# A change to a kernel

A Trainium2 kernel in Tile for eight cores. Each change is traced through the code before it is run; then its result is given, and at the end why.

## The inputs

From the reference program:

~~~python
kernel_name = 'mk_cond_seq_d2_seqx_r4_0ddc69'
~~~

The reference program's inputs, by name, type and shape, before any split over the cores:

~~~text
x: bfloat16 [4, 512, 256]
cond_1024: bfloat16 [4, 256]
L0_cond_ln1_w: bfloat16 [256]
L0_cond_ln1_b: bfloat16 [256]
L0_cond_ln2_w: bfloat16 [256]
L0_cond_ln2_b: bfloat16 [256]
L0_cond_wq: bfloat16 [256, 256]
L0_cond_bq: bfloat16 [256]
L0_cond_wk: bfloat16 [256, 256]
L0_cond_bk: bfloat16 [256]
L0_cond_wv: bfloat16 [256, 256]
L0_cond_bv: bfloat16 [256]
L0_cond_wo: bfloat16 [256, 256]
L0_cond_bo: bfloat16 [256]
L0_cond_wt_attn: bfloat16 [256, 512]
L0_cond_bt_attn: bfloat16 [512]
L0_cond_wt_ffn: bfloat16 [256, 512]
L0_cond_bt_ffn: bfloat16 [512]
L0_cond_w1: bfloat16 [256, 1024]
L0_cond_b1: bfloat16 [1024]
L0_cond_w2: bfloat16 [1024, 256]
L0_cond_b2: bfloat16 [256]
L1_cond_Wm: bfloat16 [256, 1536]
L1_cond_bm: bfloat16 [1536]
L1_cond_Lam_re: bfloat16 [64]
L1_cond_Lam_im: bfloat16 [64]
L1_cond_B_re: bfloat16 [64, 256]
L1_cond_B_im: bfloat16 [64, 256]
L1_cond_C_re: bfloat16 [256, 64]
L1_cond_C_im: bfloat16 [256, 64]
L1_cond_D_diag: bfloat16 [256]
L1_cond_log_step: bfloat16 [64]
L1_cond_Wc: bfloat16 [256, 512]
L1_cond_bc: bfloat16 [512]
L1_cond_W1: bfloat16 [256, 1024]
L1_cond_b1: bfloat16 [1024]
L1_cond_W2: bfloat16 [1024, 256]
L1_cond_b2: bfloat16 [256]
~~~

## The kernel

This version passes the check below.

~~~python
import contextlib
import ml_dtypes
import numpy as np
from concourse import bass, mybir
F32 = mybir.dt.float32
BF = mybir.dt.bfloat16
I32 = mybir.dt.int32
AF = mybir.ActivationFunctionType
ALU = mybir.AluOpType
AX = mybir.AxisListType
ENG = mybir.EngineType
EPS = 1e-5
MAGIC = 12582912.0
TWO_PI = float(2 * np.pi * (1 - 1e-6))
def input_shard_spec():
    return {
        "x": (("core_a", "core_b"), None, None),
        "cond_1024": (("core_a", "core_b"), None),
    }
def _consts():
    c = np.zeros((128, 450), np.float32)
    c[:, 0:128] = np.eye(128)
    for p in range(128):
        c[p, 128 + (p + 64) % 128] = 1.0
    c[0, 256:384] = 1.0
    for h in range(2):
        c[:, 384 + 32 * h:400 + 32 * h] = np.arange(1, 17)
        c[:, 400 + 32 * h:416 + 32 * h] = 16 * np.arange(16) + 256 * h
    c[0:64, 448] = 1.0
    c[64:, 448] = -1.0
    c[:, 449] = 1.0
    return c.astype(ml_dtypes.bfloat16)
def _selector():
    c = np.zeros((8, 2, 4, 128), np.float32)
    for r in range(8):
        c[r, r // 4, r % 4, :] = 1.0
    return c.reshape(8, 1024).astype(ml_dtypes.bfloat16)
def kernel(tc, ins, outs):
    nc = tc.nc
    out = outs[0]
    V, S, G, P = nc.vector, nc.scalar, nc.gpsimd, nc.tensor
    with contextlib.ExitStack() as es:
        sb = es.enter_context(tc.tile_pool(name="sb", bufs=1))
        wk2 = es.enter_context(tc.tile_pool(name="wk2", bufs=2))
        wk4 = es.enter_context(tc.tile_pool(name="wk4", bufs=4))
        PS = bass.MemoryType.PSUM
        pp = es.enter_context(tc.tile_pool(name="pp", bufs=1, space=PS))
        wkp9 = es.enter_context(tc.tile_pool(name="wkp9", bufs=12))
        es.enter_context(tc.manual_schedule())
        def T(name, shape, dtype=F32):
            return sb.tile(shape, dtype, name=name)
        def wview(key):
            return ins[key][:, :].rearrange("(t p) n -> p t n", p=128)
        def rview(key, lo=0, n=None):
            r = ins[key][:] if n is None else ins[key][lo:lo + n]
            return r.rearrange("(o n) -> o n", o=1)
        def chunks(key, lo=0, n=None):
            r = ins[key][:] if n is None else ins[key][lo:lo + n]
            return r.rearrange("(t p) -> t p", p=128)
        cst = T("cst", [128, 450], BF)
        ident = cst[:, 0:128]
        swp = cst[:, 128:256]
        e0 = cst[:, 256:384]
        sg = cst[:, 448:449]
        RC1 = T("RC1", [128, 128], BF)
        RC2 = T("RC2", [128, 128], BF)
        BP = T("BP", [128, 1280], BF)
        SEL = T("SEL", [128, 2, 512], BF)
        BC = T("BC", [128, 2, 128], BF)
        wqp = T("wqp", [128, 2, 16, 32], BF)
        wkp = T("wkp", [128, 2, 16, 32], BF)
        RC0 = T("RC0", [8, 128], BF)
        bS = [pp.tile([128, 512], F32, name=f"bS{i}") for i in range(3)]
        bT = [pp.tile([128, 512], F32, name=f"bT{i}") for i in range(4)]
        bA = pp.tile([128, 512], F32, name="bA")
        QM = T("QM", [128, 4, 256], BF)
        Ms = T("Ms", [128, 8, 128], BF)
        Vau = T("Vau", [128, 4, 16, 17], BF)
        ones1 = T("ones1", [1, 1], BF)
        mhalf = T("mhalf", [128, 2])
        mone = T("mone", [128, 1])
        ebase = T("ebase", [128, 1])
        hsel = T("hsel", [128, 2])
        V.memset(wqp[:], 0.0)
        V.memset(ones1[:], 1.0)
        V.memset(RC1[:], 0.0)
        V.memset(RC1[32:36, :].rearrange("p (j d) -> p j d", d=32)[:, :, 16:17], 1.0)
        V.memset(mhalf[:], -0.5)
        V.memset(RC2[:], 0.0)
        V.memset(wkp[:], 0.0)
        V.memset(ebase[:], float(np.e))
        V.memset(mone[:], -1.0)
        V.memset(hsel[:, 0:1], 0.0)
        V.memset(hsel[:, 1:2], 1.0)
        V.memset(BC[:], 0.0)
        V.memset(BP[:], 0.0)
        x_sb = T("x_sb", [128, 4, 256], BF)
        cond_r = T("cond_r", [1, 256], BF)
        R3 = T("R3", [3, 64], BF)
        wta = T("wta", [128, 2, 512], BF)
        wk_s = T("wk_s", [128, 2, 256], BF)
        wq_s = T("wq_s", [128, 2, 256], BF)
        wv_s = T("wv_s", [128, 2, 256], BF)
        wo_s = T("wo_s", [128, 2, 256], BF)
        wtf = T("wtf", [128, 2, 512], BF)
        Wm_s = T("Wm_s", [128, 2, 1536], BF)
        Wc_s = T("Wc_s", [128, 2, 512], BF)
        w1_s = T("w1_s", [128, 2, 1024], BF)
        w2_s = T("w2_s", [128, 8, 256], BF)
        W1_s = T("W1_s", [128, 2, 1024], BF)
        W2_s = T("W2_s", [128, 8, 256], BF)
        Bst = T("Bst", [128, 256], BF)
        Cst = T("Cst", [128, 2, 3, 64], BF)
        B2_r = T("B2_r", [1, 256], BF)
        cdram = nc.inline_tensor(_consts(), name="cst_tab")
        sdram = nc.inline_tensor(_selector(), name="sel_tab")
        D = nc.sync.dma_start
        Dg = G.dma_start
        def padded(t):
            return t.rearrange("p (j d) -> p j d", d=32)[:, :, 0:16]
        D(out=x_sb[:], in_=ins["x"][0].rearrange("(t p) d -> p t d", p=128))
        S.dma_start(out=cond_r[:], in_=ins["cond_1024"][:, :])
        D(out=cst[:], in_=cdram[:, :])
        D(out=wta[:], in_=wview("L0_cond_wt_attn"))
        Dg(out=RC0[0:4, :], in_=chunks("L0_cond_bt_attn"))
        Dg(out=RC0[4:6, :], in_=chunks("L0_cond_ln1_w"))
        Dg(out=RC0[6:8, :], in_=chunks("L0_cond_ln1_b"))
        for i, key in enumerate(("L1_cond_log_step", "L1_cond_Lam_im", "L1_cond_Lam_re")):
            D(out=R3[i:i + 1, :], in_=rview(key))
        D(out=wk_s[:], in_=wview("L0_cond_wk"))
        D(out=wq_s[:], in_=wview("L0_cond_wq"))
        D(out=padded(RC1[0:4, :]), in_=ins["L0_cond_bq"][:].rearrange("(g j d) -> g j d", g=4, j=4))
        D(out=padded(RC1[32:36, :]), in_=ins["L0_cond_bk"][:].rearrange("(g j d) -> g j d", g=4, j=4))
        D(out=BP[0:1, 0:256], in_=rview("L0_cond_bv"))
        D(out=wv_s[:], in_=wview("L0_cond_wv"))
        D(out=wtf[:], in_=wview("L0_cond_wt_ffn"))
        D(out=Wm_s[:], in_=wview("L1_cond_Wm"))
        D(out=Wc_s[:], in_=wview("L1_cond_Wc"))
        D(out=RC2[18:20, :], in_=chunks("L0_cond_ln2_w"))
        D(out=RC2[20:22, :], in_=chunks("L0_cond_ln2_b"))
        D(out=RC2[22:24, :], in_=chunks("L1_cond_D_diag"))
        D(out=BP[0:1, 768:1024], in_=rview("L1_cond_bm", 1280, 256))
        D(out=W2_s[:], in_=wview("L1_cond_W2"))
        D(out=B2_r[:], in_=rview("L1_cond_b2"))
        D(out=Bst[0:64, :], in_=ins["L1_cond_B_re"][:, :])
        D(out=Bst[64:128, :], in_=ins["L1_cond_B_im"][:, :])
        D(out=Cst[:, :, 0, :], in_=wview("L1_cond_C_re"))
        D(out=Cst[:, :, 1, :], in_=wview("L1_cond_C_im"))
        D(out=wo_s[:], in_=wview("L0_cond_wo"))
        D(out=BP[0:1, 256:512], in_=rview("L0_cond_bo"))
        D(out=w1_s[:], in_=wview("L0_cond_w1"))
        D(out=w2_s[:], in_=wview("L0_cond_w2"))
        D(out=BP[0:1, 512:768], in_=rview("L0_cond_b2"))
        D(out=W1_s[:], in_=wview("L1_cond_W1"))
        D(out=BC[0:8, 1, :], in_=chunks("L1_cond_b1"))
        half_v = V.partition_id() & 1
        G.memset(Ms[:], 0.0)
        half_g = G.partition_id() & 1
        slot = V.partition_id() & 6
        hm = T("hm", [128, 1])
        rv = T("rv", [128, 8, 2])
        evs = [T(f"ev{q}", [128, 8, 256], BF) for q in range(2)]
        yo = [T(f"yo{q}", [128, 256], BF) for q in range(2)]
        cc = es.enter_context(tc.collective(replica_groups=[list(range(8))], shared_outs=[rv[:], evs[0][:], evs[1][:]], sems=3))
        def gts(o, a, s1, op0, s2=None, op1=None, eng=None):
            eng = eng or G
            if op1 is None:
                eng.tensor_scalar(out=o, in0=a, scalar1=s1, scalar2=None, op0=op0)
            else:
                eng.tensor_scalar(out=o, in0=a, scalar1=s1, scalar2=s2, op0=op0, op1=op1)
        def gtt(o, a, b, op, eng=None):
            (eng or G).tensor_tensor(out=o, in0=a, in1=b, op=op)
        mv1 = T("mv1", [128, 4, 2])
        rs1 = T("rs1", [128, 4])
        ve1 = T("ve1", [128, 4])
        xh = T("xh", [128, 4, 256], BF)
        tT = T("tT", [128, 2], BF)
        r0 = T("r0", [128, 8])
        r1 = T("r1", [128, 36])
        wz = wqp[:].rearrange("p a b c -> p (a b c)")
        def warmup(n):
            for _ in range(n):
                P.matmul(bS[2][:], wz[:, 0:128], wz[:, 0:512], start=True, stop=True)
        S.preload_act_table_set("trig_and_small")
        warmup(5)
        for c in range(2):
            P.matmul(bA[:, c:c + 1], cond_r[0:1, c * 128:(c + 1) * 128], ones1[:], start=True, stop=True)
        S.copy(tT[:], bA[:, 0:2])
        warmup(3)
        for b in range(2):
            sts = []
            for t in (2 * b, 2 * b + 1):
                st = wk4.tile([128, 6], F32, name="st")
                V.bn_stats(out=st[:], in_=x_sb[:, t, :])
                sts.append(st)
            for t in (2 * b, 2 * b + 1):
                V.bn_aggr(out=mv1[:, t, :], in_=sts[t % 2][:])
            gts(ve1[:, 2 * b:2 * b + 2], mv1[:, 2 * b:2 * b + 2, 1], EPS, ALU.add, eng=V)
            gtt(rs1[:, 2 * b:2 * b + 2], ve1[:, 2 * b:2 * b + 2], mhalf[:, 0:2], ALU.pow)
        c1p = bT[0]
        for i in range(4):
            for k in range(2):
                P.matmul(c1p[:, i:i + 1], wta[:, k, i * 128:(i + 1) * 128], tT[:, k:k + 1], start=(k == 0), stop=(k == 1))
        P.matmul(bT[2][:, 0:8], RC0[:], cst[0:8, 0:8], start=True, stop=True)
        S.copy(r0[:], bT[2][:, 0:8])
        half_pe = P.partition_id() & 1
        lam = T("lam", [128, 3])
        for o in (0, 64):
            P.matmul(bT[1][o:o + 64, 0:3], R3[:], cst[0:3, 0:3], start=True, stop=True)
        S.copy(lam[:], bT[1][:, 0:3])
        warmup(1)
        tTb = T("tTb", [128, 2, 128], BF)
        md1 = T("md1", [128, 4])
        m1 = T("m1", [128, 4])
        tmp1 = T("tmp1", [128, 2])
        bq4 = T("bq4", [128, 4])
        bkc = r1[:, 32:36]
        dtc = T("dtc", [128, 1])
        th = T("th", [128, 1])
        ph = T("ph", [128, 2, 32])
        phr = T("phr", [128, 2, 32])
        E = T("E", [128, 2, 32])
        cs1 = E[:, :, 0]
        lr, li = lam[:, 2:3], lam[:, 1:2]
        lrc = T("lrc", [128, 1])
        it1 = T("it1", [128, 256])
        gtt(dtc[:], ebase[:], lam[:, 0:1], ALU.pow)
        gts(th[:], li, dtc[:], ALU.mult, float(1.0 / (2 * np.pi)), ALU.mult)
        gts(ph[:, 1, :], cst[:, bass.ds(half_g * 32 + 384, 32)], th[:], ALU.mult)
        gts(ph[:, 0, :], ph[:, 1, :], 0.25, ALU.add)
        gts(phr[:], ph[:], MAGIC, ALU.add, MAGIC, ALU.subtract)
        gtt(ph[:], ph[:], phr[:], ALU.subtract)
        xnT = T("xnT", [128, 2, 512], BF)
        tps_ = [[bS[0], bS[1]], [bT[2], bT[3]]]
        def xhat(b):
            for t in (2 * b, 2 * b + 1):
                V.tensor_scalar(out=xh[:, t, :], in0=x_sb[:, t, :], scalar1=mv1[:, t, 0:1], scalar2=rs1[:, t:t + 1],
                                op0=ALU.subtract, op1=ALU.mult)
                for d in range(2):
                    P.matmul(tps_[b][d][:, (t % 2) * 128:(t % 2 + 1) * 128], xh[:, t, d * 128:(d + 1) * 128], ident, start=True, stop=True)
        def xn_ev(b):
            cs_ = slice(b * 256, b * 256 + 256)
            S.activation(xnT[:, 0, cs_], tps_[b][0][:, 0:256], AF.Identity, scale=m1[:, 0:1], bias=m1[:, 2:3])
            V.tensor_scalar(out=xnT[:, 1, cs_], in0=tps_[b][1][:, 0:256], scalar1=m1[:, 1:2], scalar2=m1[:, 3:4], op0=ALU.mult, op1=ALU.add)
        warmup(1)
        S.copy(wkp[:, :, :, 0:16], wk_s[:].rearrange("p t (h d) -> p t h d", d=16))
        xhat(0)
        V.tensor_tensor(out=md1[:], in0=c1p[:, 0:4], in1=r0[:, 0:4], op=ALU.add)
        V.scalar_tensor_tensor(out=m1[:, 0:2], in0=md1[:, 2:4], scalar=1.0, in1=r0[:, 4:6], op0=ALU.add, op1=ALU.mult)
        V.scalar_tensor_tensor(out=tmp1[:], in0=md1[:, 2:4], scalar=1.0, in1=r0[:, 6:8], op0=ALU.add, op1=ALU.mult)
        V.tensor_tensor(out=m1[:, 2:4], in0=tmp1[:], in1=md1[:, 0:2], op=ALU.add)
        P.matmul(bA[:, 0:36], RC1[:], cst[:, 0:36], start=True, stop=True)
        P.matmul(bS[2][:], ident, x_sb[:, 0:2, :].rearrange("p a b -> p (a b)"), start=True, stop=True)
        xhat(1)
        xn_ev(0)
        S.copy(wqp[:, :, :, 0:16], wq_s[:].rearrange("p t (h d) -> p t h d", d=16))
        xn_ev(1)
        S.copy(r1[:], bA[:, 0:36])
        gts(bq4[:], r1[:, 0:4], 0.25, ALU.mult)
        G.memset(Vau[:, :, :, 16:17], 1.0)
        for _ in range(2):
            P.matmul(bS[2][:], ident, x_sb[:, 0:2, :].rearrange("p a b -> p (a b)"), start=True, stop=True)
        G.memset(QM[:], 0.0)
        G.memset(SEL[:], 0.0)
        Dg(out=RC2[0:4, :], in_=chunks("L0_cond_bt_ffn"))
        Dg(out=RC2[4:14, :], in_=chunks("L1_cond_bm", 0, 1280))
        Dg(out=RC2[14:18, :], in_=chunks("L1_cond_bc"))
        D(out=SEL[0:8, :, :].rearrange("p a b -> p (a b)"), in_=sdram[:, :])
        D(out=BC[0:8, 0, :], in_=chunks("L0_cond_b1"))
        QT = T("QT", [128, 4, 256], BF)
        KA = T("KA", [128, 4, 512], BF)
        QA = T("QA", [128, 8, 128], BF)
        def kproj(g, bank):
            for k in range(2):
                P.matmul(bank[:], wkp[:, k, 4 * g:4 * g + 4, :].rearrange("p h d -> p (h d)"), xnT[:, k, :], start=(k == 0), stop=(k == 1))
        def qproj(g, bank, o=0):
            for k in range(2):
                P.matmul(bank[:, o:o + 256], wqp[:, k, 4 * g:4 * g + 4, :].rearrange("p h d -> p (h d)"),
                         xnT[:, k, bass.ds(half_pe * 256, 256)], start=(k == 0), stop=(k == 1))
        def k_ev(g, bank):
            S.activation(KA[:, g, :], bank[:], AF.Identity, bias=bkc[:, g:g + 1])
        def q_ev(g, bank, o=0, act=False):
            if act:
                S.activation(QT[:, g, :], bank[:, o:o + 256], AF.Identity, scale=0.25, bias=bq4[:, g:g + 1])
                return
            V.tensor_scalar(out=QT[:, g, :], in0=bank[:, o:o + 256], scalar1=0.25, scalar2=bq4[:, g:g + 1], op0=ALU.mult, op1=ALU.add)
        def q_mask(g):
            G.tensor_copy(out=QM[64:96, g, :], in_=QT[64:96, g, :])
        def vproj(tt, bank):
            vp = bank[:].rearrange("p (i n) -> p i n", i=2)
            for i in range(2):
                t = 2 * tt + i
                P.matmul(vp[:, i, :], e0, BP[:, 0:256], start=True, stop=False)
                for k in range(2):
                    P.matmul(vp[:, i, :], xnT[:, k, t * 128:(t + 1) * 128], wv_s[:, k, :], start=False, stop=(k == 1))
        def v_ev(tt, bank):
            S.copy(Vau[:, 2 * tt:2 * tt + 2, :, 0:16], bank[:].rearrange("p (t h d) -> p t h d", t=2, d=16))
        def smm(u, j, full=False):
            if u > 7:
                return
            qt, g = u // 4, u % 4
            sbk = bS[(4 * u + j) % 3]
            if full:
                P.matmul(sbk[:], QM[:, g, qt * 128:(qt + 1) * 128], KA[:, g, :], start=True, stop=True)
            else:
                p = slice(32 * j, 32 * j + 32)
                P.matmul(sbk[:], QT[p, g, qt * 128:(qt + 1) * 128], KA[p, g, :], start=True, stop=True)
        def smax(u, j):
            if u > 7:
                return
            V.tensor_reduce(out=Ms[:, u, 32 * j + 16:32 * j + 17], in_=bS[(4 * u + j) % 3][:], axis=AX.X, op=ALU.max, negate=True)
        def aug(u):
            qt, g = u // 4, u % 4
            qa = bT[0][:, 0:128]
            P.matmul(qa, ident, QT[:, g, qt * 128:(qt + 1) * 128], start=True, stop=False)
            P.matmul(qa, Ms[:, u, :], ident, start=False, stop=True)
            S.copy(QA[:, u, :], qa)
        def sc_mm(u, js):
            g = u % 4
            for k in range(4):
                for j in js:
                    p = slice(32 * j, 32 * j + 32)
                    P.matmul(bT[j][:, k * 128:(k + 1) * 128], KA[p, g, k * 128:(k + 1) * 128], QA[p, u, :], start=True, stop=True)
        def sc_exp(u, js):
            for j in js:
                PT = wkp9.tile([128, 4, 128], BF, name="PT")
                S.activation(PT[:], bT[j][:].rearrange("p (k q) -> p k q", k=4), AF.Exp)
                pts[(u, j)] = PT
        pts = {}
        A = bA[:, 0:476].rearrange("p (h d) -> p h d", d=17)
        def av(u, js):
            g = u % 4
            for j in js:
                h = 4 * g + j
                slot_h = h if u < 4 else 16 + h if u < 7 else j
                PT = pts.pop((u, j))
                for k in range(4):
                    P.matmul(A[:, slot_h, :], PT[:, k, :], Vau[:, k, h, :], start=(k == 0), stop=(k == 3))
        def fill(n):
            for _ in range(n):
                P.matmul(bA[:, 340:476], ident, KA[:, 0, 0:136], start=True, stop=True)
        md = T("md", [128, 18])
        q1 = T("q1", [128, 18])
        m2 = T("m2", [128, 4])
        m4 = T("m4", [128, 4])
        diagG = T("diagG", [128, 2, 128], BF)
        diagD = T("diagD", [128, 2, 128], BF)
        CS = T("CS", [128, 2, 256])
        Crp = T("Crp", [128, 2, 256], BF)
        rc = T("rc", [128, 1])
        BT = T("BT", [128, 2, 256], BF)
        Wc1 = T("Wc1", [128, 256], BF)
        Wc2 = T("Wc2", [128, 256], BF)
        W2g = T("W2g", [128, 8, 256], BF)
        zl = T("zl", [128, 256])
        Pl = T("Pl", [128, 2, 256], BF)
        uT = T("uT", [128, 2, 256], BF)
        Y = [bS[2][:, 0:256], bS[1][:, 0:256]]
        def ln_a(Yt):
            st = wk4.tile([128, 6], F32, name="st")
            V.bn_stats(out=st[:], in_=Yt)
            mv = wk4.tile([128, 2], F32, name="mv")
            V.bn_aggr(out=mv[:], in_=st[:])
            rs = wk4.tile([128, 1], F32, name="rs")
            ve = wk4.tile([128, 1], F32, name="ve")
            gts(ve[:], mv[:, 1:2], EPS, ALU.add, eng=V)
            gtt(rs[:], ve[:], mhalf[:, 0:1], ALU.pow)
            return mv, rs
        def ln_c(Yt, mr, act=False):
            mv, rs = mr
            xc = wk4.tile([128, 256], BF, name="xc")
            if act:
                S.activation(xc[:], Yt, AF.Identity, scale=-1.0, bias=mv[:, 0:1])
                return xc, rs, -1.0
            V.tensor_scalar(out=xc[:], in0=Yt, scalar1=mv[:, 0:1], scalar2=None, op0=ALU.subtract)
            return xc, rs, 1.0
        def ln_b(mr):
            dg = wk4.tile([128, 128], BF, name="dg")
            V.tensor_scalar(out=dg[:], in0=ident, scalar1=mr[1][:], scalar2=mr[2], op0=ALU.mult, op1=ALU.mult)
            return mr[0], dg
        def ln_tr(xd):
            tp = [bS[0][:, 0:128], bA[:, 0:128]]
            for d in range(2):
                P.matmul(tp[d], xd[0][:, d * 128:(d + 1) * 128], xd[1][:], start=True, stop=True)
            return tp
        def fl(n, bank):
            for _ in range(n):
                P.matmul(bank[:, 0:128], ident, KA[:, 0, 0:128], start=True, stop=True)
        def tr_mm(xa, bank):
            tp = bank[:, 0:256].rearrange("p (d q) -> p d q", d=2)
            for d in range(2):
                P.matmul(tp[:, d, :], xa[:, d * 128:(d + 1) * 128], ident, start=True, stop=True)
            return tp
        def tr_ev(tp, dst, scale, bias, act):
            for d in range(2):
                if act and d == 1:
                    S.activation(dst[:, d, :], tp[d], AF.Identity, scale=scale[:, d:d + 1], bias=bias[:, d:d + 1])
                else:
                    V.tensor_scalar(out=dst[:, d, :], in0=tp[d], scalar1=scale[:, d:d + 1], scalar2=bias[:, d:d + 1],
                                    op0=ALU.mult, op1=ALU.add)
        def ffn_pre(lay, q, bank, warm=0):
            for i in range(warm):
                P.matmul(bank[:], ident, KA[:, 0, :], start=True, stop=True)
            P.matmul(bank[:], BC[:, lay, :], SEL[:, q, :], start=True, stop=True)
            return bank[:].rearrange("p (a b) -> p a b", a=4)
        def ffn_up(F, hn, w1, q):
            for i in range(4):
                f = 4 * q + i
                for k in range(2):
                    P.matmul(F[:, i, :], w1[:, k, f * 128:(f + 1) * 128], hn[:, k, :], start=False, stop=(k == 1), skip_group_check=True)
        def gelu(hT, F, q, func):
            S.activation(hT[:, q], F, func)
        def ffn_dn(hT, q, w2, bcol, Yt):
            for i in range(4):
                f = 4 * q + i
                P.matmul(Yt, hT[:, q, i, :], w2[:, f, :], start=False, stop=(f == 7), skip_group_check=True)
        def y_init(qt):
            P.matmul(Y[qt], ident, x_sb[:, bass.ds(half_pe * 2 + qt, 1), :].rearrange("p a b -> p (a b)"), start=True, stop=False)
            P.matmul(Y[qt], e0, BP[:, 256:512], start=False, stop=False)
        def ot_ev(tp, qt):
            oT = wk2.tile([128, 2, 128], BF, name="oT")
            if isinstance(tp, list):
                V.tensor_copy(out=oT[:, 0, :], in_=tp[0])
                S.copy(oT[:, 1, :], tp[1])
            else:
                V.tensor_copy(out=oT[:], in_=tp)
            for k in range(2):
                P.matmul(Y[qt], oT[:, k, :], wo_s[:, k, :], start=False, stop=(k == 1))
        def s5_up(qt, bank):
            qs = slice(qt * 128, (qt + 1) * 128)
            up = bank[:, 0:256].rearrange("p (d q) -> p d q", d=2)
            for i in range(2):
                for k in range(2):
                    P.matmul(up[:, i, :], BT[:, k, i * 128:(i + 1) * 128], uT[:, k, qs], start=(k == 0), stop=(k == 1))
            return up
        def s5_rot(up, qt):
            qs = slice(qt * 128, (qt + 1) * 128)
            t12 = wk2.tile([128, 2, 128], F32, name="t12")
            V.tensor_tensor(out=t12[:], in0=up, in1=CS[:, :, qs], op=ALU.mult)
            return t12
        def s5_w(t12, qt):
            w = wk2.tile([128, 128], F32, name="w")
            gtt(w[:], t12[:, 0, :], t12[:, 1, :], ALU.add, eng=(G if qt == 0 else V))
            return w
        def s5_scan(w, qt):
            qs = slice(qt * 128, (qt + 1) * 128)
            V.tensor_tensor_scan(out=zl[:, qs], data0=rc[:].broadcast_to([128, 128]), data1=w[:],
                                 initial=(0.0 if qt == 0 else zl[:, 127:128]), op0=ALU.mult, op1=ALU.add)
        def s5_diag(qt):
            qs = slice(qt * 128, (qt + 1) * 128)
            for d in range(2):
                P.matmul(Y[qt][:, d * 128:(d + 1) * 128], uT[:, d, qs], diagD[:, d, :], start=False, stop=False, skip_group_check=True)
        def s5_pl(qt):
            qs = slice(qt * 128, (qt + 1) * 128)
            V.tensor_tensor(out=Pl[:, :, qs], in0=CS[:, :, qs],
                            in1=zl[:, qs].rearrange("p (o l) -> p o l", o=1).broadcast_to([128, 2, 128]), op=ALU.mult)
        def s5_out(qt):
            qs = slice(qt * 128, (qt + 1) * 128)
            P.matmul(Y[qt], Pl[:, 0, qs], Wc1[:], start=False, stop=False, skip_group_check=True)
            P.matmul(Y[qt], Pl[:, 1, qs], Wc2[:], start=False, stop=False, skip_group_check=True)
        def pre_exp0():
            S.activation(rc[:], lrc[:], AF.Exp)
        def pre_exp():
            rpow = T("rpow", [128, 256])
            S.activation(rpow[:], it1[:], AF.Exp, scale=lrc[:])
            return rpow
        cr = T("cr", [128, 42])
        r2, c2r = cr[:, 0:24], cr[:, 24:42]
        def pre_cv(ns):
            for n in ns:
                c1 = 500 + n if n < 4 else 472 + n
                W, c0 = (wtf, n * 128) if n < 4 else (Wm_s, (n - 4) * 128) if n < 14 else (Wc_s, (n - 14) * 128)
                for k in range(2):
                    P.matmul(bA[:, c1:c1 + 1], W[:, k, c0:c0 + 128], tT[:, k:k + 1], start=(k == 0), stop=(k == 1))
        def pre_r2():
            P.matmul(bA[:, 476:500], RC2[:], cst[:, 0:24], start=True, stop=True)
        def pre_cols1():
            S.copy(cr[:, 0:28], bA[:, 476:504])
            gtt(md[:, 0:4], c2r[:, 0:4], r2[:, 0:4], ALU.add)
            gts(q1[:, 0:4], md[:, 0:4], 1.0, ALU.add)
            gtt(m2[:, 0:2], q1[:, 2:4], r2[:, 18:20], ALU.mult)
            m2t = T("m2t", [128, 2])
            gtt(m2t[:], q1[:, 2:4], r2[:, 20:22], ALU.mult)
            gtt(m2[:, 2:4], m2t[:], md[:, 0:2], ALU.add)
        def pre_cols2():
            S.copy(cr[:, 28:42], bA[:, 476:490])
            gtt(md[:, 4:18], c2r[:, 4:18], r2[:, 4:18], ALU.add)
            gts(q1[:, 4:18], md[:, 4:18], 1.0, ALU.add)
            for d in range(2):
                gts(diagG[:, d, :], ident, md[:, 8 + d:9 + d], ALU.mult)
        def pre_cols3():
            gtt(m4[:, 0:2], q1[:, 14:16], q1[:, 12:14], ALU.mult)
            m4t = T("m4t", [128, 2])
            gtt(m4t[:], q1[:, 12:14], md[:, 16:18], ALU.mult)
            gtt(m4[:, 2:4], m4t[:], md[:, 10:12], ALU.add)
            gD = T("gD", [128, 2])
            gtt(gD[:], md[:, 8:10], r2[:, 22:24], ALU.mult)
            gD_ref.append(gD)
        gD_ref = []
        def pre_tables_a():
            Ea = E[:, :, 16:32].rearrange("p c (a o) -> p c a o", o=1)
            Eb = E[:, :, 0:16].rearrange("p c (o b) -> p c o b", o=1)
            def ab(ca, cb):
                return Ea[:, ca].broadcast_to([128, 16, 16]), Eb[:, cb].broadcast_to([128, 16, 16])
            tq = T("tq", [128, 4, 256])
            for i, (ca, cb) in enumerate(((0, 0), (1, 1), (1, 0), (0, 1))):
                a, b = ab(ca, cb)
                gtt(tq[:, i, :].rearrange("p (a b) -> p a b", a=16), a, b, ALU.mult)
            gtt(CS[:, 0, :], tq[:, 0, :], tq[:, 1, :], ALU.subtract)
            gtt(CS[:, 1, :], tq[:, 2, :], tq[:, 3, :], ALU.add)
        def pre_rph(rpow):
            rph = T("rph", [128, 256])
            gts(rph[:], rpow[:], hm[:], ALU.mult)
            return rph
        def pre_Crp(rph):
            for i in range(2):
                gtt(Crp[:, i, :], CS[:, i, :], rph[:], ALU.mult)
        def pre_B():
            nr = T("nr", [128, 2])
            gts(nr[:, 0:1], cs1[:, 0:1], rc[:], ALU.mult, -1.0, ALU.add)
            gts(nr[:, 1:2], cs1[:, 1:2], rc[:], ALU.mult)
            den = T("den", [128, 4])
            gtt(den[:, 0:1], lr, lr, ALU.mult)
            gtt(den[:, 1:2], li, li, ALU.mult)
            gtt(den[:, 2:3], den[:, 0:1], den[:, 1:2], ALU.add)
            rden = T("rden", [128, 1])
            gtt(rden[:], den[:, 2:3], mone[:], ALU.pow)
            gg = T("gg", [128, 6])
            gtt(gg[:, 0:1], nr[:, 0:1], lr, ALU.mult)
            gtt(gg[:, 1:2], nr[:, 1:2], li, ALU.mult)
            gtt(gg[:, 0:1], gg[:, 0:1], gg[:, 1:2], ALU.add)
            gtt(gg[:, 2:3], nr[:, 1:2], lr, ALU.mult)
            gtt(gg[:, 3:4], nr[:, 0:1], li, ALU.mult)
            gtt(gg[:, 2:3], gg[:, 2:3], gg[:, 3:4], ALU.subtract)
            gre = T("gre", [128, 1])
            gim = T("gim", [128, 1])
            gtt(gre[:], gg[:, 0:1], rden[:], ALU.mult)
            gtt(gim[:], gg[:, 2:3], rden[:], ALU.mult)
            sgim = T("sgim", [128, 1])
            gtt(sgim[:], gim[:], sg, ALU.mult)
            ngre = T("ngre", [128, 1])
            gts(ngre[:], gre[:], sg, ALU.mult, -1.0, ALU.mult)
            Gb = T("Gb", [128, 256], BF)
            gt1 = T("gt1", [128, 4, 128])
            gts(gt1[:, 0, :], swp, sgim[:], ALU.mult)
            gts(gt1[:, 1, :], swp, ngre[:], ALU.mult)
            gts(gt1[:, 2, :], ident, gre[:], ALU.mult)
            gts(gt1[:, 3, :], ident, gim[:], ALU.mult)
            gtt(Gb[:].rearrange("p (a b) -> p a b", a=2), gt1[:, 0:2, :], gt1[:, 2:4, :], ALU.add)
            Gb_ref.append(Gb)
        Gb_ref = []
        def pre_B2():
            bp = bS[1][:].rearrange("p (d n) -> p d n", d=2)
            for d in range(2):
                P.matmul(bp[:, d, :], Bst[:, d * 128:(d + 1) * 128], Gb_ref[0][:], start=True, stop=True)
            return bp
        def pre_B2b(bp):
            V.tensor_copy(out=BT[:], in_=bp)
        def pre_C():
            sg2 = T("sg2", [128, 1])
            G.tensor_copy(out=Cst[:, :, 2, :], in_=Cst[:, :, 0, :])
            gts(sg2[:], sg, 2.0, ALU.mult)
            return sg2
        def pre_C2a():
            wp = bT[0][:].rearrange("p (d n) -> p d n", d=2)
            for i in range(2):
                for d in range(2):
                    P.matmul(wp[:, i, d * 128:(d + 1) * 128], Cst[:, d, i:i + 2, :].rearrange("p a b -> p (a b)"), diagG[:, d, :], start=True, stop=True)
            return wp
        def pre_C2b(wp, sg2):
            S.activation(Wc1[:], wp[:, 0, :], AF.Copy, scale=sg2[:])
            S.activation(Wc2[:], wp[:, 1, :], AF.Copy, scale=-2.0)
        gf = T("gf", [128, 256], BF)
        def pre_gf():
            gfp = bT[0][:, 256:512]
            P.matmul(gfp, e0, BP[:, 768:1024], start=True, stop=False)
            for k in range(2):
                P.matmul(gfp, tTb[:, k, :], Wm_s[:, k, 1280:1536], start=False, stop=(k == 1))
            return gfp
        def pre_W2(gf, fs):
            for f in fs:
                gtt(W2g[:, f, :], W2_s[:, f, :], gf[:], ALU.mult)
        def pre_b2(gf):
            gtt(BP[0:1, 1024:1280], B2_r[:], gf[0:1, :], ALU.mult)
        kproj(0, bT[0])
        k_ev(0, bT[0])
        qproj(0, bT[1])
        q_ev(0, bT[1])
        kproj(1, bT[2])
        qproj(1, bT[3])
        for j in range(3):
            smm(0, j)
        q_ev(1, bT[3])
        k_ev(1, bT[2])
        S.activation(E[:], ph[:], AF.Sin, scale=TWO_PI)
        S.preload_act_table_set("exp_and_others")
        kproj(2, bA)
        qproj(2, bT[3])
        smax(0, 0)
        smm(0, 3)
        k_ev(2, bA)
        q_ev(2, bT[3], 0, True)
        smax(0, 1)
        vproj(0, bT[0])
        smm(1, 0)
        v_ev(0, bT[0])
        smax(0, 2)
        smm(1, 1)
        qproj(3, bT[3], 256)
        smax(0, 3)
        gtt(lrc[:], lr, dtc[:], ALU.mult)
        G.tensor_copy(out=tTb[:], in_=tT[:].rearrange("p (k o) -> p k o", o=1).broadcast_to([128, 2, 128]))
        for g in range(2):
            q_mask(g)
        G.iota(it1[:], pattern=[[1, 256]], base=1, channel_multiplier=0, allow_small_or_imprecise_dtypes=True)
        rec0 = T("rec0", [128, 16])
        on0 = T("on0", [128, 16, 16], BF)
        CV = {1: range(0, 4), 2: range(4, 7), 3: range(7, 10), 4: range(10, 14), 5: range(14, 18)}
        for u in range(7):
            if u == 1:
                gfp = pre_gf()
            aug(u)
            smm(u + 1, 2, u >= 1)
            if u == 1:
                S.copy(gf[:], gfp)
                pre_exp0()
            if u > 0:
                sc_exp(u - 1, (2, 3))
            if u > 1:
                av(u - 2, (2, 3))
            if u > 0:
                av(u - 1, (0, 1))
            if u == 0:
                q_ev(3, bT[3], 256, True)
                vproj(1, bT[2])
                v_ev(1, bT[2])
            smax(u + 1, 0)
            if u == 0:
                q_mask(2)
                q_mask(3)
            smm(u + 1, 3)
            sc_mm(u, (0, 1))
            smax(u + 1, 1)
            smm(u + 2, 0)
            sc_exp(u, (0, 1))
            smax(u + 1, 2)
            smm(u + 2, 1)
            sc_mm(u, (2, 3))
            smax(u + 1, 3)
            if u == 0:
                kproj(3, bA)
                k_ev(3, bA)
            if u in CV:
                pre_cv(CV[u])
            if u == 1:
                pre_r2()
            if u > 0:
                fill({5: 5, 6: 0}.get(u, 4))
            if u == 0:
                pre_tables_a()
            if u == 1:
                pre_cols1()
                pre_W2(gf, range(8))
                pre_B()
            if u == 5:
                pre_cols2()
        sc_exp(6, (2,))
        V.reciprocal(out=rec0[:], in_=A[:, 0:16, 16])
        V.tensor_copy(out=hm[:], in_=hsel[:, bass.ds(half_v, 1)])
        V.tensor_tensor(out=on0[:], in0=A[:, 0:16, 0:16], in1=rec0[:].rearrange("p (h o) -> p h o", o=1).broadcast_to([128, 16, 16]), op=ALU.mult)
        aug(7)
        sc_exp(6, (3,))
        av(5, (2, 3))
        av(6, (0, 1))
        y_init(0)
        ot0 = tr_mm(on0[:].rearrange("p h d -> p (h d)"), bS[0])
        sc_mm(7, (0, 1))
        sc_exp(7, (0, 1))
        av(6, (2,))
        sc_mm(7, (2, 3))
        sc_exp(7, (2, 3))
        av(6, (3,))
        rec1 = T("rec1", [128, 16])
        on1 = T("on1", [128, 16, 16], BF)
        def norm1(lo, hi):
            a = 16 + lo if lo < 12 else lo - 12
            b = a + hi - lo
            V.reciprocal(out=rec1[:, lo:hi], in_=A[:, a:b, 16])
            V.tensor_tensor(out=on1[:, lo:hi, :], in0=A[:, a:b, 0:16],
                            in1=rec1[:, lo:hi].rearrange("p (h o) -> p h o", o=1).broadcast_to([128, hi - lo, 16]), op=ALU.mult)
        bp = pre_B2()
        ot_ev(ot0, 0)
        norm1(0, 12)
        pre_B2b(bp)
        mr0 = ln_a(Y[0])
        x0 = ln_c(Y[0], mr0)
        rpow = pre_exp()
        S.preload_act_table_set("gelu_and_others")
        F0 = [ffn_pre(0, 0, bT[0])]
        av(7, (0,))
        av(7, (1,))
        F0.append(ffn_pre(0, 1, bT[1]))
        fl(4, bT[2])
        y_init(1)
        av(7, (2,))
        fl(3, bT[2])
        av(7, (3,))
        pre_cols3()
        for d in range(2):
            gts(diagD[:, d, :], ident, gD_ref[0][:, d:d + 1], ALU.mult)
        sg2 = pre_C()
        rph = pre_rph(rpow)
        norm1(12, 16)
        x0 = ln_b(x0)
        P.matmul(Y[0], e0, BP[:, 512:768], start=False, stop=False, skip_group_check=True)
        F1 = [ffn_pre(0, 0, bT[2]), None]
        onf = on1[:].rearrange("p h d -> p (h d)")
        ot1 = tr_mm(onf, bT[3])
        hn0 = wk2.tile([128, 2, 128], BF, name="hn")
        tp = ln_tr(x0)
        ot_ev(ot1, 1)
        F1[1] = ffn_pre(0, 1, bT[3])
        tr_ev(tp, hn0, m2[:, 0:2], m2[:, 2:4], True)
        ffn_up(F0[0], hn0, w1_s, 0)
        hT0 = wk2.tile([128, 2, 4, 128], BF, name="hT")
        gelu(hT0, F0[0], 0, AF.Gelu)
        ffn_up(F0[1], hn0, w1_s, 1)
        gelu(hT0, F0[1], 1, AF.Gelu)
        mr1 = ln_a(Y[1])
        pre_Crp(rph)
        x1 = ln_c(Y[1], mr1)
        P.matmul(Y[1], e0, BP[:, 512:768], start=False, stop=False, skip_group_check=True)
        ffn_dn(hT0, 0, w2_s, 512, Y[0])
        x1 = ln_b(x1)
        hn1 = wk2.tile([128, 2, 128], BF, name="hn")
        tp = ln_tr(x1)
        ffn_dn(hT0, 1, w2_s, 512, Y[0])
        tr_ev(tp, hn1, m2[:, 0:2], m2[:, 2:4], True)
        mr0 = ln_a(Y[0])
        xb0 = ln_c(Y[0], mr0)
        fl(6, bT[0])
        hT1 = wk2.tile([128, 2, 4, 128], BF, name="hT")
        for q in range(2):
            ffn_up(F1[q], hn1, w1_s, q)
            gelu(hT1, F1[q], q, AF.Gelu)
        xb0 = ln_b(xb0)
        tp = ln_tr(xb0)
        tr_ev(tp, uT[:, :, 0:128], q1[:, 6:8], md[:, 4:6], True)
        ffn_dn(hT1, 0, w2_s, 512, Y[1])
        ffn_dn(hT1, 1, w2_s, 512, Y[1])
        up0 = s5_up(0, bT[1])
        wp = pre_C2a()
        pre_C2b(wp, sg2)
        t12 = s5_rot(up0, 0)
        w0 = s5_w(t12, 0)
        s5_diag(0)
        mr1 = ln_a(Y[1])
        pre_b2(gf)
        xb1 = ln_c(Y[1], mr1)
        s5_scan(w0, 0)
        fl(16, bT[1])
        xb1 = ln_b(xb1)
        tp = ln_tr(xb1)
        tr_ev(tp, uT[:, :, 128:256], q1[:, 6:8], md[:, 4:6], True)
        s5_pl(0)
        S.preload_act_table_set("gelu_apprx_tanh_and_others")
        up1 = s5_up(1, bT[0])
        s5_out(0)
        s5_diag(1)
        t12 = s5_rot(up1, 1)
        s5_scan(s5_w(t12, 1), 1)
        fl(18, bT[1])
        zin = T("zin", [128, 1])
        Pc = T("Pc", [128, 2, 256], BF)
        cc.remote_dma_broadcast_einops(rv[:], zl[:, 254:256], remote_sem=cc.sems[0], repeat="R p f -> S p R f")
        s5_pl(1)
        s5_out(1)
        F = [[None, None], [None, None]]
        fl(8, bT[1])
        cc.wait_inc(cc.sems[0], 16, acquire=[rv[:]])
        V.tensor_copy(out=zin[:], in_=rv[:, bass.ds(slot, 1), 1:2].rearrange("p a b -> p (a b)"))
        for qt in range(2):
            qs = slice(qt * 128, (qt + 1) * 128)
            V.tensor_scalar(out=Pc[:, :, qs], in0=Crp[:, :, qs], scalar1=zin[:], scalar2=None, op0=ALU.mult)
        mrs = []
        for qt in range(2):
            qs = slice(qt * 128, (qt + 1) * 128)
            P.matmul(Y[qt], Pc[:, 0, qs], Wc1[:], start=False, stop=False, skip_group_check=True)
            P.matmul(Y[qt], Pc[:, 1, qs], Wc2[:], start=False, stop=True, skip_group_check=True)
            mrs.append(ln_c(Y[qt], ln_a(Y[qt]), True))
            if qt == 1:
                x0 = ln_b(mrs[0])
        hT = [wk2.tile([128, 2, 4, 128], BF, name="hT") for _ in range(2)]
        F[0][0] = ffn_pre(1, 0, bT[0])
        F[1][0] = ffn_pre(1, 0, bT[2])
        fl(6, bT[1])
        F[0][1] = ffn_pre(1, 1, bT[1])
        fl(4, bT[3])
        hns = [wk2.tile([128, 2, 128], BF, name="hn") for _ in range(2)]
        tp = ln_tr(x0)
        tr_ev(tp, hns[0], m4[:, 0:2], m4[:, 2:4], True)
        x1 = ln_b(mrs[1])
        for qt in range(2):
            P.matmul(Y[qt], e0, BP[:, 1024:1280], start=False, stop=False, skip_group_check=True)
        F[1][1] = ffn_pre(1, 1, bT[3])
        ffn_up(F[0][0], hns[0], W1_s, 0)
        tp = ln_tr(x1)
        tr_ev(tp, hns[1], m4[:, 0:2], m4[:, 2:4], True)
        gelu(hT[0], F[0][0], 0, AF.Gelu_apprx_tanh)
        ffn_up(F[0][1], hns[0], W1_s, 1)
        gelu(hT[0], F[0][1], 1, AF.Gelu_apprx_tanh)
        ffn_up(F[1][0], hns[1], W1_s, 0)
        gelu(hT[1], F[1][0], 0, AF.Gelu_apprx_tanh)
        ffn_up(F[1][1], hns[1], W1_s, 1)
        gelu(hT[1], F[1][1], 1, AF.Gelu_apprx_tanh)
        ffn_dn(hT[0], 0, W2g, 1024, Y[0])
        ffn_dn(hT[0], 1, W2g, 1024, Y[0])
        ffn_dn(hT[1], 0, W2g, 1024, Y[1])
        ffn_dn(hT[1], 1, W2g, 1024, Y[1])
        of = out[:, :, :].rearrange("b l d -> (b l) d").rearrange("(r t p) d -> p t r d", r=8, t=2)
        for qt in range(2):
            V.tensor_copy(out=yo[qt][:], in_=Y[qt])
            cc.remote_dma_broadcast_einops(evs[qt][:], yo[qt][:], remote_sem=cc.sems[1 + qt], repeat="R p f -> S p R f")
        for qt in range(2):
            cc.wait_inc(cc.sems[1 + qt], 16, acquire=[evs[qt][:]])
            nc.sync.dma_start(out=of[:, qt, :, :], in_=evs[qt][:])
~~~

## The check

Each version is built for the chip and then run in the instruction-level simulator with its race detector on. The run must end, and the outputs must be finite and agree with the reference within bounds. A version can fail by a data race, a semaphore race, a deadlock, NaN or inf, wrong values, a read of memory that it has not written, or a refusal by the build. The simulator fills memory that was never written with NaN and refuses most reads of bytes that still belong to an earlier tile. Tile gives a tile its slot at its first write; tiles of one tag take their slots in the order in which the code first writes them, while other ready work may be reordered; a deadlock over slots is found when the kernel is built. The race detector takes semaphore waits and drains, with what follows from them, as order. Queue order serves between TensorE's matmuls and transposes, except in the row-tile case below; on another engine it does not order a compute instruction's write after an earlier compute instruction's read, whatever the distance. It also counts as data races, when nothing orders them, two engines on one PSUM bank and 32-partition quadrant, reads included; two matmuls from different row tiles of one tiling mode into one bank and quadrant; and two Pool instructions in which different Q7 cores both read or both write the same 16 partitions, the cores being counted from each operand's start partition. A wait on an engine's compute instruction covers its earlier compute instructions. Most reads of SBUF or PSUM bytes last written under another tensor's name are refused, padding included.

## Change 1, to the kernel above

~~~diff
--- before.py
+++ after.py
@@ -336,9 +336,9 @@
                 PT = pts.pop((u, j))
                 for k in range(4):
                     P.matmul(A[:, slot_h, :], PT[:, k, :], Vau[:, k, h, :], start=(k == 0), stop=(k == 3))
-        def fill(n):
+        def fill(n, lo=340):
             for _ in range(n):
-                P.matmul(bA[:, 340:476], ident, KA[:, 0, 0:136], start=True, stop=True)
+                P.matmul(bA[:, lo:476], ident, KA[:, 0, 0:476 - lo], start=True, stop=True)
         md = T("md", [128, 18])
         q1 = T("q1", [128, 18])
         m2 = T("m2", [128, 4])
@@ -619,17 +619,23 @@
         for u in range(7):
             if u == 1:
                 gfp = pre_gf()
+            if u > 1:
+                av(u - 2, (2, 3))
+            smm(u + 1, 2, u >= 1)
             aug(u)
-            smm(u + 1, 2, u >= 1)
             if u == 1:
                 S.copy(gf[:], gfp)
                 pre_exp0()
             if u > 0:
                 sc_exp(u - 1, (2, 3))
-            if u > 1:
-                av(u - 2, (2, 3))
             if u > 0:
                 av(u - 1, (0, 1))
+            if u in CV:
+                pre_cv(CV[u])
+            if u == 1:
+                pre_r2()
+            if u > 0:
+                fill({4: 5, 5: 5, 6: 6}.get(u, 4), 408 if u == 6 else 340)
             if u == 0:
                 q_ev(3, bT[3], 256, True)
                 vproj(1, bT[2])
@@ -650,12 +656,6 @@
             if u == 0:
                 kproj(3, bA)
                 k_ev(3, bA)
-            if u in CV:
-                pre_cv(CV[u])
-            if u == 1:
-                pre_r2()
-            if u > 0:
-                fill({5: 5, 6: 0}.get(u, 4))
             if u == 0:
                 pre_tables_a()
             if u == 1:
~~~

### Trace

1. The hunks, in order.
- `fill(n, lo=340)`: the left column of bank `bA` and the width of the moving slice `KA[:, 0, 0:476 - lo]` become parameters.
- Loop head: `av(u - 2, (2, 3))` moves to the front (reads `PT` and `Vau`, writes `bA`), and `smm(u + 1, 2, ...)` moves ahead of `aug(u)` (banks `bS`, `bT[0]`).
- `pre_cv`, `pre_r2` and `fill` move from behind `sc_mm(u, (2, 3))` to just behind `av(u - 1, (0, 1))`. Fill counts become 5 at u=4, 5 at u=5, and 6 at u=6 with `lo`=408.
- The old copies are removed from the lower place.

2. Does the fill at u=6 destroy attention output? A slot is 17 columns. `slot_h` is h for u<4 and 16+h for u=4..6. So u=4 owns slots 16..19 (columns 272:340), u=5 owns 20..23 (340:408), and u=6 owns 24..27 (408:476). In trip 6, `av(4, (2, 3))` writes slots 18 and 19, and `av(5, (0, 1))` writes 20 and 21 (340:374). Only then does `fill(6, 408)` write 408:476. Those columns get their real values from the `av(6, ...)` calls behind the loop. Nothing valid is overwritten, and `lo`=408 is what makes it so.

3. The earlier fills use 340:476. Trip 1 has written slots 0 and 1; trip 4 writes 10, 11 and then 12, 13; trip 5 writes 14, 15 and then 16, 17 (272:306). No unit-5 output exists before trip 6. The count of 5 at u=4 repeats the same write. The moving slice is 136 or 68 columns, matching the output, within one bank and legal.

4. Do the `start=True` fills break an open group in `bA`? The Trainium skill's PSUM page says a first matmul clears the written bits of the whole bank in its quadrants and leaves the data. Each `av` head is four consecutive matmuls ending with `stop=(k == 3)`, and each `pre_cv` column is two ending with `stop=(k == 1)`. `fill` and `pre_r2` are single matmuls. Every group is closed before the next start, so cleared bits cost nothing.

5. Are the conditioning columns complete when read? In trip 1 `pre_cv` writes n=0..3 to 500:504 and `pre_r2` writes 476:500. `pre_cols1`, still at the foot of that trip, reads 476:504. In trips 2 to 5, n=4..17 goes to 476:490, after that copy in code order, and `pre_cols2` at the foot of trip 5 reads 476:490. Fills stop at 476. In trip 0 neither `u in CV` nor `u > 0` holds, so `kproj(3, bA)` and `k_ev(3, bA)` still come before the first moved write. Tile's same-bank tracking makes PE wait for the ACT reads.

6. Is each `PT` present at the earlier `av`? Trip 2 pops `(0, 2)` and `(0, 3)`, put there by `sc_exp(u - 1, (2, 3))` in trip 1. Trip 6 pops `(4, 2)` and `(4, 3)`, made in trip 5. The pops now precede the two new `PT` tiles of `sc_exp(u - 1, (2, 3))`, so fewer than before are live against 12 slots. No slot cycle arises.

7. Is `smm` before `aug` safe? `smm(u + 1, 2)` uses score index 4u+6, whose bank was last used by index 4u+3, that is `(u, 3)`. `smax(u, 3)` was issued in the preceding trip, or before the loop for u=0. For u=0: index 6, bank `bS[0]`, read by `smax(0, 3)` after `smm(0, 3)`. The vector read stands between row tiles 96 and 64, so these two matmuls cannot meet in the bank.

8. Operands of that `smm`: trip 1 takes `QM[:, 2]`, written by `q_mask(2)` in trip 0; trip 2 takes `QM[:, 3]` from `q_mask(3)`. `QT` and `KA` of group 1 are filled before trip 0. In trip 6, u+1=7 is still valid. `aug(u)` needs `Ms[:, u, :]`, completed by that same `smax(u, 3)`.

9. `bT[0]` in trip 1: `pre_gf` closes its group in 256:512, then `aug(1)` starts in 0:128 and leaves that data. `S.copy(gf[:], gfp)` stays behind it and before `sc_mm`. The new `smm` between them writes `bS[1]`, another bank.

10. Could the order form a cycle or a PSUM race? The code uses `manual_schedule()`, and every consumer still follows its producer in the text, so the waits for data point backwards only; the slots are the matter of step 6. After the loop, `V.reciprocal` reads slots 0..15, last written in trip 5, and waits on `bA`; `av(5, (2, 3))` follows it as before.

11. No fault was found. The riskiest access is the trip-6 fill after `av(5, (0, 1))`; the argument `408 if u == 6 else 340` keeps it off slots 20 and 21. The forecast is a pass.

Verdict before the run: it passes the check (chance of passing: 95 in 100).

### Result

The version passed the check.

## Why change 1 passed

A near version produced NaN or inf:

~~~text
concourse.bass_interp.WorkerFailure: Worker process crashed during simulation: 1 (exit code 1), 2 (exit code 1), 3 (exit code 1), 4 (exit code 1), 5 (exit code 1), 6 (exit code 1), 7 (exit code 1), 8 (exit code 1)
Worker 1 raised bass_rust.NonfiniteError: rec1_922 has 1920 nonfinite elements, 7.8125%
(The other workers' errors are in this exception's `raised`, and on stderr.)
~~~

From that version to this one:

~~~diff
--- before.py
+++ after.py
@@ -337,7 +337,7 @@
                 for k in range(4):
                     P.matmul(A[:, slot_h, :], PT[:, k, :], Vau[:, k, h, :], start=(k == 0), stop=(k == 3))
-        def fill(n):
+        def fill(n, lo=340):
             for _ in range(n):
-                P.matmul(bA[:, 340:476], ident, KA[:, 0, 0:136], start=True, stop=True)
+                P.matmul(bA[:, lo:476], ident, KA[:, 0, 0:476 - lo], start=True, stop=True)
         md = T("md", [128, 18])
         q1 = T("q1", [128, 18])
@@ -636,5 +636,5 @@
                 pre_r2()
             if u > 0:
-                fill({4: 5, 5: 5}.get(u, 4))
+                fill({4: 5, 5: 5, 6: 6}.get(u, 4), 408 if u == 6 else 340)
             if u == 0:
                 q_ev(3, bT[3], 256, True)
~~~

The change moves `fill` ahead of the second half of the trip, right behind `av(u - 1, (0, 1))`. It could break most easily in trip 6: `av(5, (0, 1))` has just written slots 20 and 21, columns 340:374 of `bA`, and a `start=True` matmul overwrites what it covers. In this version `408 if u == 6 else 340` confines the fill to 408:476, slots 24 to 27, whose real values come from the `av(6, ...)` calls behind the loop.

The near version ran four fills over 340:476 there. Column 16 of slots 20 and 21 holds the softmax denominators. The fill replaced them with `KA[:, 0, 16]` and `KA[:, 0, 33]`. In `KA`, rows 17 to 31 of each group of 32 are zero, because `wkp` and `RC1` were cleared there; that is 60 partitions. `V.reciprocal` in `norm1(0, 12)` then yields 60 × 2 = 120 infinities among 128 × 12 = 1536 values, the 7.8125% of the message. Its 1920 is likely 120 counted 16 times through the broadcast of `rec1`.

The overwriting rule is the Trainium skill's PSUM page on `first_mm`; the column map comes from the code.

The trace in hindsight. The forecast was right. Step 2 decided it: recounted, u=5 owns 340:408, u=6 owns 408:476, and `lo`=408 spares slots 20 and 21. Step 3 also holds: trip 5 ends at slot 17, column 306, so the fills from 340 touch no output before trip 6. The bank numbers of steps 7 and 9, `bS[0]` and `bS[1]`, recount correctly.



Step 10 rests partly on a guess, since the effect of `manual_schedule()` is not in the printed code; the pass settles that doubt for the build and the simulator, as it does the slot-cycle question of step 6. A chip was not run.

To carry over. When filler matmuls move to another place in a loop, list for each trip which accumulator columns already hold live results and compare them with the filler's output range, the last trip included.
